# A change to a kernel

A Trainium2 kernel in Tile for eight cores. Each change is traced through the code before it is run; then its result is given, and at the end why.

## The inputs

From the reference program:

~~~python
kernel_name = 'mk_flamingo_gated_d1_seqx_r8_e623b3'
~~~

The reference program's inputs, by name, type and shape, before any split over the cores:

~~~text
x: bfloat16 [64, 128, 128]
ctx_1024: bfloat16 [64, 120, 128]
g_xattn: bfloat16 [1]
g_ffn: bfloat16 [1]
L0_xattn_W_out: bfloat16 [128, 128]
L0_xattn_b_out: bfloat16 [128]
L0_ffn_ln_w: bfloat16 [128]
L0_ffn_ln_b: bfloat16 [128]
L0_ffn_router_w: bfloat16 [128, 8]
L0_ffn_gate_w: bfloat16 [8, 128, 256]
L0_ffn_up_w: bfloat16 [8, 128, 256]
L0_ffn_down_w: bfloat16 [8, 256, 128]
L0_ffn_sh_gate: bfloat16 [128, 256]
L0_ffn_sh_up: bfloat16 [128, 256]
L0_ffn_sh_down: bfloat16 [256, 128]
~~~

## The kernel

This version passes the check below.

~~~python
import math
from contextlib import ExitStack
import concourse.bass as bass
from concourse import mybir
from concourse.libnrt import (
    PhysicalAddress,
    get_dma_mask_from_physical,
    logical_to_physical_core_id,
)
BF = mybir.dt.bfloat16
F32 = mybir.dt.float32
FR = mybir.dt.float32r
ALU = mybir.AluOpType
ACTF = mybir.ActivationFunctionType
AX = mybir.AxisListType
ET = mybir.EngineType
EPS = 1e-5
NC = 8
B = 8
S = 128
H = 128
K = 120
E = 8
CH = 2
BPC = B // CH
T = BPC * S
def input_shard_spec():
    ax = ("core_a", "core_b", "hbm")
    return {"x": (ax, None, None), "ctx_1024": (ax, None, None)}
def kernel(tc, ins, outs):
    with ExitStack() as ctx:
        _body(ctx, tc, ins, outs)
def _body(ctx, tc, ins, outs):
    nc = tc.nc
    out = outs[0]
    cst = ctx.enter_context(tc.sbuf_pool(name="cst", bufs=1))
    wk = ctx.enter_context(tc.sbuf_pool(name="wk", bufs=4))
    ps = ctx.enter_context(tc.psum_pool(name="ps", bufs=8))
    def bank(shape, dt, name):
        return ps.tile(shape, dt, name=name, tag="bank")
    xs, cs = [], []
    for p in range(4):
        xt = cst.tile([S, 2, H], BF, name=f"x{p}")
        ct = cst.tile([K, 2, H], BF, name=f"c{p}")
        nc.sync.dma_start(out=xt[:], in_=ins["x"][2 * p : 2 * p + 2].rearrange("b s h -> s b h"))
        nc.scalar.dma_start(out=ct[:], in_=ins["ctx_1024"][2 * p : 2 * p + 2].rearrange("b s h -> s b h"))
        xs.append(xt)
        cs.append(ct)
    def load(name, shape, src, dt=BF):
        t = cst.tile(shape, dt, name=name)
        nc.sync.dma_start(out=t[:], in_=src)
        return t
    wout = load("wout", [H, H], ins["L0_xattn_W_out"][:, :])
    gx = load("gx", [128, 1], ins["g_xattn"][:].partition_broadcast(128))
    gf = load("gf", [128, 1], ins["g_ffn"][:].partition_broadcast(128))
    bo = load("bo", [128, H], ins["L0_xattn_b_out"][:].partition_broadcast(128))
    lnw_b = load("lnwb", [H, 1], ins["L0_ffn_ln_w"][:].unsqueeze(1))
    lnb_b = load("lnbb", [H, 1], ins["L0_ffn_ln_b"][:].unsqueeze(1))
    rw = load("rw", [H, E], ins["L0_ffn_router_w"][:, :])
    gw = load("gw", [H, E, 256], ins["L0_ffn_gate_w"][:, :, :].rearrange("e h i -> h e i"))
    uw = load("uw", [H, E, 256], ins["L0_ffn_up_w"][:, :, :].rearrange("e h i -> h e i"))
    sg = load("sg", [H, 256], ins["L0_ffn_sh_gate"][:, :])
    su = load("su", [H, 256], ins["L0_ffn_sh_up"][:, :])
    sd = load("sd", [128, 2, H], ins["L0_ffn_sh_down"][:, :].rearrange("(k i) h -> i k h", k=2))
    dw = load("dw", [128, E, 2, H], ins["L0_ffn_down_w"][:, :, :].rearrange("e (k i) h -> i e k h", k=2))
    ident = cst.tile([128, 128], BF, name="ident")
    nc.gpsimd.memset(ident[:], 0.0)
    nc.gpsimd.affine_select(
        out=ident[:], in_=ident[:], pattern=[[-1, 128]], compare_op=ALU.not_equal, fill=1.0, base=0, channel_multiplier=1
    )
    nhalf = cst.tile([128, 8], F32, name="nhalf")
    nc.gpsimd.memset(nhalf[:], -0.5)
    tgx = cst.tile([128, 1], F32, name="tgx")
    tgf = cst.tile([128, 1], F32, name="tgf")
    nc.scalar.activation(tgx[:], gx[:], ACTF.Tanh)
    nc.scalar.activation(tgf[:], gf[:], ACTF.Tanh)
    lnw = cst.tile([128, 1], F32, name="lnw")
    lnb = cst.tile([128, 1], F32, name="lnb")
    nc.vector.tensor_copy(lnw[:], lnw_b[:])
    nc.vector.tensor_copy(lnb[:], lnb_b[:])
    bx = cst.tile([128, H], F32, name="bx")
    nc.vector.tensor_scalar(out=bx[:], in0=bo[:], scalar1=tgx[:], scalar2=None, op0=ALU.mult)
    wT_ps = bank([H, H], BF, "wT_ps")
    nc.tensor.transpose(wT_ps[:], wout[:], ident[:])
    wT = cst.tile([H, H], FR, name="wT")
    nc.vector.tensor_copy(wT[:], wT_ps[:])
    idr = cst.tile([128, 128], FR, name="idr")
    nc.vector.tensor_copy(idr[:], ident[:])
    idf = cst.tile([128, 128], F32, name="idf")
    nc.vector.tensor_copy(idf[:], ident[:])
    rwf = cst.tile([H, E], F32, name="rwf")
    nc.vector.tensor_copy(rwf[:], rw[:])
    xfT = [cst.tile([H, T], BF, name=f"xfT{c}") for c in range(CH)]
    base = [cst.tile([S, 2, H], F32, name=f"base{p}") for p in range(4)]
    wm = [cst.tile([S, 2, E], BF, name=f"wm{p}") for p in range(4)]
    def attention(p):
        xt, ct = xs[p], cs[p]
        st = wk.tile([S, 2, 6], F32, name="st")
        mv = wk.tile([S, 2, 2], F32, name="mv")
        xc = wk.tile([S, 2, H], FR, name="xc")
        for i in range(2):
            nc.vector.bn_stats(out=st[:, i, :], in_=xt[:, i, :])
            nc.vector.bn_aggr(out=mv[:, i, :], in_=st[:, i, :])
            nc.vector.tensor_scalar(out=xc[:, i, :], in0=xt[:, i, :], scalar1=mv[:, i, 0:1], scalar2=None, op0=ALU.subtract)
        ve = wk.tile([S, 2], F32, name="ve")
        rs = wk.tile([S, 2], F32, name="rs")
        nc.gpsimd.tensor_scalar(out=ve[:], in0=mv[:, :, 1], scalar1=EPS, scalar2=float(H), op0=ALU.add, op1=ALU.mult)
        nc.gpsimd.tensor_tensor(out=rs[:], in0=ve[:], in1=nhalf[:, 0:2], op=ALU.pow)
        xb = wk.tile([S, 2, H], F32, name="xb")
        nc.gpsimd.tensor_tensor(out=xb[:], in0=xt[:], in1=bx[:].unsqueeze(1).to_broadcast([S, 2, H]), op=ALU.add)
        cT_ps = bank([H, 2, K], BF, "cT_ps")
        xT_ps = bank([H, 2, S], FR, "xT_ps")
        for i in range(2):
            nc.tensor.transpose(cT_ps[:, i, :], ct[:, i, :], ident[0:K, 0:K])
        for i in range(2):
            nc.tensor.transpose(xT_ps[:, i, :], xc[:, i, :], idr[:])
        cT = wk.tile([H, 2, K], FR, name="cT")
        xT = wk.tile([H, 2, S], FR, name="xT")
        nc.scalar.copy(cT[:], cT_ps[:])
        nc.scalar.copy(xT[:], xT_ps[:])
        V_ps = bank([K, 2, H], F32, "V_ps")
        S_ps = bank([S, 2, K], F32, "S_ps")
        for i in range(2):
            nc.tensor.matmul(V_ps[:, i, :], cT[:, i, :], wT[:], start=True, stop=True)
        for i in range(2):
            nc.tensor.matmul(S_ps[:, i, :], xT[:, i, :], cT[:, i, :], start=True, stop=True)
        V = wk.tile([K, 2, H], FR, name="V")
        nc.scalar.mul(V[:], V_ps[:], tgx[0:K])
        mx = wk.tile([S, 2], F32, name="mx")
        nb = wk.tile([S, 2], F32, name="nb")
        nc.vector.reduce_max(mx[:], S_ps[:], axis=AX.X)
        nc.vector.scalar_tensor_tensor(out=nb[:], in0=mx[:], scalar=-1.0, in1=rs[:], op0=ALU.mult, op1=ALU.mult)
        P = wk.tile([S, 2, K], FR, name="P")
        den = wk.tile([S, 2], F32, name="den")
        for i in range(2):
            nc.scalar.activation(
                P[:, i, :], S_ps[:, i, :], ACTF.Exp, bias=nb[:, i : i + 1], scale=rs[:, i : i + 1], accum_out=den[:, i : i + 1]
            )
        PT_ps = bank([K, 2, S], FR, "PT_ps")
        for i in range(2):
            nc.tensor.transpose(PT_ps[:, i, :], P[:, i, :], idr[:])
        PT = wk.tile([K, 2, S], FR, name="PT")
        nc.vector.tensor_copy(PT[:], PT_ps[:])
        O_ps = bank([S, 2, H], F32, "O_ps")
        for i in range(2):
            nc.tensor.matmul(O_ps[:, i, :], PT[:, i, :], V[:, i, :], start=True, stop=True)
        rden = wk.tile([S, 2], F32, name="rden")
        nc.vector.reciprocal(rden[:], den[:])
        x1 = wk.tile([S, 2, H], F32, name="x1")
        st1 = wk.tile([S, 2, 6], F32, name="st1")
        mv1 = wk.tile([S, 2, 2], F32, name="mv1")
        for i in range(2):
            nc.vector.scalar_tensor_tensor(
                out=x1[:, i, :], in0=O_ps[:, i, :], scalar=rden[:, i : i + 1], in1=xb[:, i, :], op0=ALU.mult, op1=ALU.add
            )
            nc.vector.bn_stats(out=st1[:, i, :], in_=x1[:, i, :])
            nc.vector.bn_aggr(out=mv1[:, i, :], in_=st1[:, i, :])
        ve1 = wk.tile([S, 2, 2], F32, name="ve1")
        r1 = wk.tile([S, 2, 2], F32, name="r1")
        nc.gpsimd.tensor_scalar(out=ve1[:, 0, :], in0=mv1[:, :, 1], scalar1=1.0 + EPS, scalar2=EPS * EPS, op0=ALU.mult, op1=ALU.add)
        nc.gpsimd.tensor_scalar(out=ve1[:, 1, :], in0=mv1[:, :, 1], scalar1=EPS, scalar2=None, op0=ALU.add)
        nc.gpsimd.tensor_tensor(out=r1[:], in0=ve1[:], in1=nhalf[:, 0:4].rearrange("p (a b) -> p a b", a=2), op=ALU.pow)
        z = wk.tile([S, 2, H], F32, name="z")
        for i in range(2):
            nc.vector.tensor_scalar(
                out=z[:, i, :], in0=x1[:, i, :], scalar1=mv1[:, i, 0:1], scalar2=r1[:, 0, i : i + 1], op0=ALU.subtract, op1=ALU.mult
            )
        a1 = wk.tile([S, 2], F32, name="a1")
        b1 = wk.tile([S, 2], F32, name="b1")
        a2 = wk.tile([S, 2], F32, name="a2")
        nc.gpsimd.tensor_scalar(out=a1[:], in0=r1[:, 1, :], scalar1=tgf[:], scalar2=None, op0=ALU.mult)
        nc.gpsimd.tensor_tensor(out=b1[:], in0=a1[:], in1=mv1[:, :, 0], op=ALU.mult)
        nc.gpsimd.tensor_scalar(out=a2[:], in0=a1[:], scalar1=1.0, scalar2=None, op0=ALU.add)
        for i in range(2):
            nc.gpsimd.tensor_scalar(
                out=base[p][:, i, :], in0=x1[:, i, :], scalar1=a2[:, i : i + 1], scalar2=b1[:, i : i + 1], op0=ALU.mult, op1=ALU.subtract
            )
        zT_ps = bank([H, 2, S], F32, "zT_ps")
        for i in range(2):
            nc.tensor.transpose(zT_ps[:, i, :], z[:, i, :], idf[:])
        c, q = divmod(p, 2)
        xfs = xfT[c][:, q * 256 : (q + 1) * 256]
        xf32 = wk.tile([H, 256], F32, name="xf32")
        nc.scalar.activation(xf32[:], zT_ps[:].rearrange("h a s -> h (a s)"), ACTF.Identity, bias=lnb[:], scale=lnw[:])
        nc.gpsimd.tensor_copy(xfs, xf32[:])
        lg_ps = bank([S, 2, E], F32, "lg_ps")
        for i in range(2):
            nc.tensor.matmul(lg_ps[:, i, :], xf32[:, i * S : (i + 1) * S], rwf[:], start=True, stop=True)
        ml = wk.tile([S, 2], F32, name="ml")
        nc.vector.reduce_max(ml[:], lg_ps[:], axis=AX.X)
        th = wk.tile([S, 2], F32, name="th")
        nc.scalar.activation(th[:], ml[:], ACTF.Tanh, scale=0.5)
        oh = wk.tile([S, 2, E], F32, name="oh")
        nc.vector.tensor_tensor(out=oh[:], in0=lg_ps[:], in1=ml[:].unsqueeze(2).to_broadcast([S, 2, E]), op=ALU.is_equal)
        w = wk.tile([S, 2], F32, name="w")
        nc.vector.tensor_scalar(out=w[:], in0=th[:], scalar1=0.5, scalar2=0.5, op0=ALU.mult, op1=ALU.add)
        nc.vector.tensor_tensor(out=wm[p][:], in0=oh[:], in1=w[:].unsqueeze(2).to_broadcast([S, 2, E]), op=ALU.mult)
    res = [cst.tile([S, BPC, H], BF, name=f"res{c}") for c in range(CH)]
    def ffn(c):
        mw = []
        G = [bank([128, T], F32, f"G{k}") for k in range(2)]
        U = [bank([128, T], F32, f"U{k}") for k in range(2)]
        for e in range(E):
            m_ps = bank([128, T], F32, "m_ps")
            for j in range(BPC):
                nc.tensor.matmul(
                    m_ps[:, j * S : (j + 1) * S],
                    wm[2 * c + j // 2][:, j % 2, e : e + 1].to_broadcast([S, 128]),
                    ident[:],
                    start=True,
                    stop=True,
                )
            m = wk.tile([128, T], BF, name="m", bufs=10)
            nc.scalar.copy(m[:], m_ps[:])
            mw.append(m)
            xe = wk.tile([128, T], BF, name="xe")
            nc.vector.tensor_tensor(out=xe[:], in0=xfT[c][:], in1=m[:], op=ALU.mult)
            for k in range(2):
                nc.tensor.matmul(G[k][:], gw[:, e, k * 128 : (k + 1) * 128], xe[:], start=(e == 0), stop=(e == E - 1))
                nc.tensor.matmul(U[k][:], uw[:, e, k * 128 : (k + 1) * 128], xe[:], start=(e == 0), stop=(e == E - 1))
        hm = wk.tile([128, 2, T], BF, name="hm", bufs=2)
        for k in range(2):
            s = wk.tile([128, T], BF, name="s")
            nc.scalar.activation(s[:], G[k][:], ACTF.Silu)
            nc.vector.tensor_tensor(out=hm[:, k, :], in0=s[:], in1=U[k][:], op=ALU.mult)
        hs = wk.tile([128, 2, T], BF, name="hs", bufs=2)
        for k in range(2):
            g_ps = bank([128, T], F32, "g_ps")
            u_ps = bank([128, T], F32, "u_ps")
            nc.tensor.matmul(g_ps[:], sg[:, k * 128 : (k + 1) * 128], xfT[c][:], start=True, stop=True)
            nc.tensor.matmul(u_ps[:], su[:, k * 128 : (k + 1) * 128], xfT[c][:], start=True, stop=True)
            s = wk.tile([128, T], BF, name="s")
            nc.scalar.activation(s[:], g_ps[:], ACTF.Silu)
            nc.vector.tensor_tensor(out=hs[:, k, :], in0=s[:], in1=u_ps[:], op=ALU.mult)
        hes = []
        for e in range(E):
            he = wk.tile([128, 2, T], BF, name="he", bufs=10)
            for k in range(2):
                nc.vector.scalar_tensor_tensor(
                    out=he[:, k, :], in0=mw[e][:], scalar=0.0, in1=hm[:, k, :], op0=ALU.is_gt, op1=ALU.mult
                )
            hes.append(he)
        for j in range(BPC):
            Y = bank([S, H], F32, "Y")
            n = 0
            for k in range(2):
                nc.tensor.matmul(Y[:], hs[:, k, j * S : (j + 1) * S], sd[:, k, :], start=(n == 0), stop=False)
                n += 1
            for e in range(E):
                for k in range(2):
                    n += 1
                    nc.tensor.matmul(Y[:], hes[e][:, k, j * S : (j + 1) * S], dw[:, e, k, :], start=False, stop=(n == 18))
            nc.vector.scalar_tensor_tensor(
                out=res[c][:, j, :], in0=Y[:], scalar=tgf[:], in1=base[2 * c + j // 2][:, j % 2, :], op0=ALU.mult, op1=ALU.add
            )
    recv = [cst.tile([S, NC, BPC, H], BF, name=f"recv{c}") for c in range(CH)]
    def exchange(c, tcc):
        for arm in tc.SwitchCoreId([ET.Pool, ET.SP], n=128):
            rank = arm.logical % NC
            if rank == 0:
                total = 0
                for r in range(1, NC):
                    src = logical_to_physical_core_id(arm.logical + r, arm.node_id_4, trn_type="TRN2")
                    total += bin(get_dma_mask_from_physical(src, arm.pa.phys)).count("1")
                nc.sync.dma_start(
                    out=out[c * BPC : (c + 1) * BPC].rearrange("b s h -> s b h"), in_=res[c][:]
                )
                tcc.wait_entry_barrier(synchronizes=[recv[c][:]])
                tcc.wait_inc(tcc.sems[c], total, acquire=[recv[c][:]])
                for r in range(1, NC):
                    nc.sync.dma_start(
                        out=out[r * B + c * BPC : r * B + (c + 1) * BPC].rearrange("b s h -> s b h"), in_=recv[c][:, r]
                    )
            else:
                dst = logical_to_physical_core_id(arm.logical - rank, arm.node_id_4, trn_type="TRN2")
                pa = PhysicalAddress.from_phys(dst)
                tcc.remote_dma(
                    recv[c][:, rank],
                    res[c][:],
                    remote_sem=tcc.sems[c],
                    pid=pa.pnc,
                    routing_id=pa.rid,
                    dma_engine_mask=get_dma_mask_from_physical(arm.pa.phys, dst),
                )
    for p in range(4):
        attention(p)
    with tc.collective(replica_groups=[list(range(NC))], shared_outs=[r[:] for r in recv], sems=CH) as tcc:
        for c in range(CH):
            ffn(c)
            exchange(c, tcc)
~~~

## The check

Each version is built for the chip and then run in the instruction-level simulator with its race detector on. The run must end, and the outputs must be finite and agree with the reference within bounds. A version can fail by a data race, a semaphore race, a deadlock, NaN or inf, wrong values, a read of memory that it has not written, or a refusal by the build. The simulator fills memory that was never written with NaN and refuses most reads of bytes that still belong to an earlier tile. Tile gives a tile its slot at its first write; tiles of one tag take their slots in the order in which the code first writes them, while other ready work may be reordered; a deadlock over slots is found when the kernel is built.

## Change 1, to the kernel above

~~~diff
--- before.py
+++ after.py
@@ -51,11 +51,13 @@
         nc.sync.dma_start(out=t[:], in_=src)
         return t
     wout = load("wout", [H, H], ins["L0_xattn_W_out"][:, :])
-    gx = load("gx", [128, 1], ins["g_xattn"][:].partition_broadcast(128))
-    gf = load("gf", [128, 1], ins["g_ffn"][:].partition_broadcast(128))
+    gg = cst.tile([128, 2], BF, name="gg")
+    nc.gpsimd.dma_start(out=gg[:, 0:1], in_=ins["g_xattn"][:].partition_broadcast(128))
+    nc.gpsimd.dma_start(out=gg[:, 1:2], in_=ins["g_ffn"][:].partition_broadcast(128))
     bo = load("bo", [128, H], ins["L0_xattn_b_out"][:].partition_broadcast(128))
-    lnw_b = load("lnwb", [H, 1], ins["L0_ffn_ln_w"][:].unsqueeze(1))
-    lnb_b = load("lnbb", [H, 1], ins["L0_ffn_ln_b"][:].unsqueeze(1))
+    lnwb_b = cst.tile([128, 2], BF, name="lnwb_b")
+    nc.gpsimd.dma_start(out=lnwb_b[:, 0:1], in_=ins["L0_ffn_ln_w"][:].unsqueeze(1))
+    nc.gpsimd.dma_start(out=lnwb_b[:, 1:2], in_=ins["L0_ffn_ln_b"][:].unsqueeze(1))
     rw = load("rw", [H, E], ins["L0_ffn_router_w"][:, :])
     gw = load("gw", [H, E, 256], ins["L0_ffn_gate_w"][:, :, :].rearrange("e h i -> h e i"))
     uw = load("uw", [H, E, 256], ins["L0_ffn_up_w"][:, :, :].rearrange("e h i -> h e i"))
@@ -68,84 +70,98 @@
     nc.gpsimd.affine_select(
         out=ident[:], in_=ident[:], pattern=[[-1, 128]], compare_op=ALU.not_equal, fill=1.0, base=0, channel_multiplier=1
     )
-    nhalf = cst.tile([128, 8], F32, name="nhalf")
-    nc.gpsimd.memset(nhalf[:], -0.5)
-    tgx = cst.tile([128, 1], F32, name="tgx")
-    tgf = cst.tile([128, 1], F32, name="tgf")
-    nc.scalar.activation(tgx[:], gx[:], ACTF.Tanh)
-    nc.scalar.activation(tgf[:], gf[:], ACTF.Tanh)
-    lnw = cst.tile([128, 1], F32, name="lnw")
-    lnb = cst.tile([128, 1], F32, name="lnb")
-    nc.vector.tensor_copy(lnw[:], lnw_b[:])
-    nc.vector.tensor_copy(lnb[:], lnb_b[:])
+    idx = cst.tile([128, 3 * 128], FR, name="idx")
+    nc.gpsimd.memset(idx[:].bitcast(F32), 0.0)
+    nc.gpsimd.tensor_copy(idx[:, 128:256], ident[:])
+    idr = idx[:, 128:256]
+    idf = cst.tile([128, 128], F32, name="idf")
+    nc.gpsimd.tensor_copy(idf[:], ident[:])
+    g2 = cst.tile([128, 2], F32, name="g2")
+    nc.scalar.activation(g2[:], gg[:], ACTF.Exp, scale=2.0)
+    tg = cst.tile([128, 2], F32, name="tg")
+    nc.vector.tensor_scalar(out=g2[:], in0=g2[:], scalar1=1.0, scalar2=None, op0=ALU.add)
+    nc.vector.reciprocal(g2[:], g2[:])
+    nc.vector.tensor_scalar(out=tg[:], in0=g2[:], scalar1=-2.0, scalar2=1.0, op0=ALU.mult, op1=ALU.add)
+    tgx, tgf = tg[:, 0:1], tg[:, 1:2]
+    lnwb = cst.tile([128, 2], F32, name="lnwb")
+    nc.vector.tensor_copy(lnwb[:], lnwb_b[:])
+    lnw, lnb = lnwb[:, 0:1], lnwb[:, 1:2]
+    rwf = cst.tile([H, E], F32, name="rwf")
+    nc.vector.tensor_copy(rwf[:], rw[:])
     bx = cst.tile([128, H], F32, name="bx")
-    nc.vector.tensor_scalar(out=bx[:], in0=bo[:], scalar1=tgx[:], scalar2=None, op0=ALU.mult)
+    nc.vector.tensor_scalar(out=bx[:], in0=bo[:], scalar1=tgx, scalar2=None, op0=ALU.mult)
     wT_ps = bank([H, H], BF, "wT_ps")
     nc.tensor.transpose(wT_ps[:], wout[:], ident[:])
     wT = cst.tile([H, H], FR, name="wT")
     nc.vector.tensor_copy(wT[:], wT_ps[:])
-    idr = cst.tile([128, 128], FR, name="idr")
-    nc.vector.tensor_copy(idr[:], ident[:])
-    idf = cst.tile([128, 128], F32, name="idf")
-    nc.vector.tensor_copy(idf[:], ident[:])
-    rwf = cst.tile([H, E], F32, name="rwf")
-    nc.vector.tensor_copy(rwf[:], rw[:])
+    beps = cst.tile([128, 3], F32, name="beps")
+    nc.gpsimd.memset(beps[:, 0:1], H * EPS)
+    nc.gpsimd.memset(beps[:, 1:2], EPS * EPS)
+    nc.gpsimd.memset(beps[:, 2:3], EPS)
     xfT = [cst.tile([H, T], BF, name=f"xfT{c}") for c in range(CH)]
-    base = [cst.tile([S, 2, H], F32, name=f"base{p}") for p in range(4)]
+    base = [cst.tile([S, 2, H], FR, name=f"base{p}") for p in range(4)]
     wm = [cst.tile([S, 2, E], BF, name=f"wm{p}") for p in range(4)]
     def attention(p):
         xt, ct = xs[p], cs[p]
         st = wk.tile([S, 2, 6], F32, name="st")
         mv = wk.tile([S, 2, 2], F32, name="mv")
         xc = wk.tile([S, 2, H], FR, name="xc")
+        cT_ps = bank([H, 2, K], BF, "cT_ps")
+        for i in range(2):
+            nc.tensor.transpose(cT_ps[:, i, :], ct[:, i, :], ident[0:K, 0:K])
         for i in range(2):
             nc.vector.bn_stats(out=st[:, i, :], in_=xt[:, i, :])
             nc.vector.bn_aggr(out=mv[:, i, :], in_=st[:, i, :])
             nc.vector.tensor_scalar(out=xc[:, i, :], in0=xt[:, i, :], scalar1=mv[:, i, 0:1], scalar2=None, op0=ALU.subtract)
-        ve = wk.tile([S, 2], F32, name="ve")
+        cT = wk.tile([H, 2, K], FR, name="cT")
+        nc.scalar.copy(cT[:], cT_ps[:])
+        yield
+        xT_ps = bank([H, 2, S], FR, "xT_ps")
+        for i in range(2):
+            nc.tensor.transpose(xT_ps[:, i, :], xc[:, i, :], idr)
+        V_ps = bank([K, 2, H], F32, "V_ps")
+        for i in range(2):
+            nc.tensor.matmul(V_ps[:, i, :], cT[:, i, :], wT[:], start=True, stop=True)
         rs = wk.tile([S, 2], F32, name="rs")
-        nc.gpsimd.tensor_scalar(out=ve[:], in0=mv[:, :, 1], scalar1=EPS, scalar2=float(H), op0=ALU.add, op1=ALU.mult)
-        nc.gpsimd.tensor_tensor(out=rs[:], in0=ve[:], in1=nhalf[:, 0:2], op=ALU.pow)
+        nc.scalar.activation(rs[:], mv[:, :, 1], ACTF.Ln, scale=float(H), bias=beps[:, 0:1])
+        nc.scalar.activation(rs[:], rs[:], ACTF.Exp, scale=-0.5)
+        yield
+        xT = wk.tile([H, 2, S], FR, name="xT")
+        nc.scalar.copy(xT[:], xT_ps[:].bitcast(F32))
+        yield
+        S_ps = bank([S, 2, K], F32, "S_ps")
+        for i in range(2):
+            nc.tensor.matmul(S_ps[:, i, :], xT[:, i, :], cT[:, i, :], start=True, stop=True)
         xb = wk.tile([S, 2, H], F32, name="xb")
         nc.gpsimd.tensor_tensor(out=xb[:], in0=xt[:], in1=bx[:].unsqueeze(1).to_broadcast([S, 2, H]), op=ALU.add)
-        cT_ps = bank([H, 2, K], BF, "cT_ps")
-        xT_ps = bank([H, 2, S], FR, "xT_ps")
-        for i in range(2):
-            nc.tensor.transpose(cT_ps[:, i, :], ct[:, i, :], ident[0:K, 0:K])
-        for i in range(2):
-            nc.tensor.transpose(xT_ps[:, i, :], xc[:, i, :], idr[:])
-        cT = wk.tile([H, 2, K], FR, name="cT")
-        xT = wk.tile([H, 2, S], FR, name="xT")
-        nc.scalar.copy(cT[:], cT_ps[:])
-        nc.scalar.copy(xT[:], xT_ps[:])
-        V_ps = bank([K, 2, H], F32, "V_ps")
-        S_ps = bank([S, 2, K], F32, "S_ps")
-        for i in range(2):
-            nc.tensor.matmul(V_ps[:, i, :], cT[:, i, :], wT[:], start=True, stop=True)
-        for i in range(2):
-            nc.tensor.matmul(S_ps[:, i, :], xT[:, i, :], cT[:, i, :], start=True, stop=True)
         V = wk.tile([K, 2, H], FR, name="V")
-        nc.scalar.mul(V[:], V_ps[:], tgx[0:K])
+        nc.scalar.mul(V[:], V_ps[:], tg[0:K, 0:1])
+        yield
         mx = wk.tile([S, 2], F32, name="mx")
         nb = wk.tile([S, 2], F32, name="nb")
         nc.vector.reduce_max(mx[:], S_ps[:], axis=AX.X)
         nc.vector.scalar_tensor_tensor(out=nb[:], in0=mx[:], scalar=-1.0, in1=rs[:], op0=ALU.mult, op1=ALU.mult)
+        yield
         P = wk.tile([S, 2, K], FR, name="P")
         den = wk.tile([S, 2], F32, name="den")
         for i in range(2):
             nc.scalar.activation(
                 P[:, i, :], S_ps[:, i, :], ACTF.Exp, bias=nb[:, i : i + 1], scale=rs[:, i : i + 1], accum_out=den[:, i : i + 1]
             )
+        yield
         PT_ps = bank([K, 2, S], FR, "PT_ps")
         for i in range(2):
-            nc.tensor.transpose(PT_ps[:, i, :], P[:, i, :], idr[:])
+            nc.tensor.transpose(PT_ps[:, i, :], P[:, i, :], idr)
+        yield
         PT = wk.tile([K, 2, S], FR, name="PT")
         nc.vector.tensor_copy(PT[:], PT_ps[:])
-        O_ps = bank([S, 2, H], F32, "O_ps")
-        for i in range(2):
-            nc.tensor.matmul(O_ps[:, i, :], PT[:, i, :], V[:, i, :], start=True, stop=True)
         rden = wk.tile([S, 2], F32, name="rden")
         nc.vector.reciprocal(rden[:], den[:])
+        yield
+        O_ps = bank([S, 2, H], F32, "O_ps")
+        for i in range(2):
+            nc.tensor.matmul(O_ps[:, i, :], PT[:, i, :], V[:, i, :], start=True, stop=True)
+        yield
         x1 = wk.tile([S, 2, H], F32, name="x1")
         st1 = wk.tile([S, 2, 6], F32, name="st1")
         mv1 = wk.tile([S, 2, 2], F32, name="mv1")
@@ -155,47 +171,51 @@
             )
             nc.vector.bn_stats(out=st1[:, i, :], in_=x1[:, i, :])
             nc.vector.bn_aggr(out=mv1[:, i, :], in_=st1[:, i, :])
-        ve1 = wk.tile([S, 2, 2], F32, name="ve1")
+        yield
         r1 = wk.tile([S, 2, 2], F32, name="r1")
-        nc.gpsimd.tensor_scalar(out=ve1[:, 0, :], in0=mv1[:, :, 1], scalar1=1.0 + EPS, scalar2=EPS * EPS, op0=ALU.mult, op1=ALU.add)
-        nc.gpsimd.tensor_scalar(out=ve1[:, 1, :], in0=mv1[:, :, 1], scalar1=EPS, scalar2=None, op0=ALU.add)
-        nc.gpsimd.tensor_tensor(out=r1[:], in0=ve1[:], in1=nhalf[:, 0:4].rearrange("p (a b) -> p a b", a=2), op=ALU.pow)
+        nc.scalar.activation(r1[:, 0, :], mv1[:, :, 1], ACTF.Ln, scale=1.0 + EPS, bias=beps[:, 1:2])
+        nc.scalar.activation(r1[:, 1, :], mv1[:, :, 1], ACTF.Ln, bias=beps[:, 2:3])
+        nc.scalar.activation(r1[:], r1[:], ACTF.Exp, scale=-0.5)
+        yield
         z = wk.tile([S, 2, H], F32, name="z")
         for i in range(2):
             nc.vector.tensor_scalar(
                 out=z[:, i, :], in0=x1[:, i, :], scalar1=mv1[:, i, 0:1], scalar2=r1[:, 0, i : i + 1], op0=ALU.subtract, op1=ALU.mult
             )
-        a1 = wk.tile([S, 2], F32, name="a1")
+        yield
+        zT_ps = bank([H, 2, S], F32, "zT_ps")
+        for i in range(2):
+            nc.tensor.transpose(zT_ps[:, i, :], z[:, i, :], idf[:])
+        yield
+        c, q = divmod(p, 2)
+        xf32 = wk.tile([H, 256], F32, name="xf32")
+        nc.scalar.activation(xf32[:], zT_ps[:].rearrange("h a s -> h (a s)"), ACTF.Identity, bias=lnb, scale=lnw)
+        yield
+        nc.gpsimd.tensor_copy(xfT[c][:, q * 256 : (q + 1) * 256], xf32[:])
+        lg_ps = bank([S, 2, E], F32, "lg_ps")
+        for i in range(2):
+            nc.tensor.matmul(lg_ps[:, i, :], xf32[:, i * S : (i + 1) * S], rwf[:], start=True, stop=True)
+        yield
+        ml = wk.tile([S, 2], F32, name="ml")
+        nc.vector.reduce_max(ml[:], lg_ps[:], axis=AX.X)
+        oh = wk.tile([S, 2, E], F32, name="oh")
+        nc.vector.tensor_tensor(out=oh[:], in0=lg_ps[:], in1=ml[:].unsqueeze(2).to_broadcast([S, 2, E]), op=ALU.is_equal)
+        w = wk.tile([S, 2], F32, name="w")
+        nc.scalar.activation(w[:], ml[:], ACTF.Exp, scale=-1.0)
+        yield
+        nc.vector.tensor_scalar(out=w[:], in0=w[:], scalar1=1.0, scalar2=None, op0=ALU.add)
+        nc.vector.reciprocal(w[:], w[:])
+        nc.vector.tensor_tensor(out=wm[p][:], in0=oh[:], in1=w[:].unsqueeze(2).to_broadcast([S, 2, E]), op=ALU.mult)
+        a2 = wk.tile([S, 2], F32, name="a2")
         b1 = wk.tile([S, 2], F32, name="b1")
-        a2 = wk.tile([S, 2], F32, name="a2")
-        nc.gpsimd.tensor_scalar(out=a1[:], in0=r1[:, 1, :], scalar1=tgf[:], scalar2=None, op0=ALU.mult)
-        nc.gpsimd.tensor_tensor(out=b1[:], in0=a1[:], in1=mv1[:, :, 0], op=ALU.mult)
-        nc.gpsimd.tensor_scalar(out=a2[:], in0=a1[:], scalar1=1.0, scalar2=None, op0=ALU.add)
+        nc.gpsimd.tensor_scalar(out=a2[:], in0=r1[:, 1, :], scalar1=tgf, scalar2=None, op0=ALU.mult)
+        nc.gpsimd.tensor_tensor(out=b1[:], in0=a2[:], in1=mv1[:, :, 0], op=ALU.mult)
+        nc.gpsimd.tensor_scalar(out=a2[:], in0=a2[:], scalar1=1.0, scalar2=None, op0=ALU.add)
         for i in range(2):
             nc.gpsimd.tensor_scalar(
                 out=base[p][:, i, :], in0=x1[:, i, :], scalar1=a2[:, i : i + 1], scalar2=b1[:, i : i + 1], op0=ALU.mult, op1=ALU.subtract
             )
-        zT_ps = bank([H, 2, S], F32, "zT_ps")
-        for i in range(2):
-            nc.tensor.transpose(zT_ps[:, i, :], z[:, i, :], idf[:])
-        c, q = divmod(p, 2)
-        xfs = xfT[c][:, q * 256 : (q + 1) * 256]
-        xf32 = wk.tile([H, 256], F32, name="xf32")
-        nc.scalar.activation(xf32[:], zT_ps[:].rearrange("h a s -> h (a s)"), ACTF.Identity, bias=lnb[:], scale=lnw[:])
-        nc.gpsimd.tensor_copy(xfs, xf32[:])
-        lg_ps = bank([S, 2, E], F32, "lg_ps")
-        for i in range(2):
-            nc.tensor.matmul(lg_ps[:, i, :], xf32[:, i * S : (i + 1) * S], rwf[:], start=True, stop=True)
-        ml = wk.tile([S, 2], F32, name="ml")
-        nc.vector.reduce_max(ml[:], lg_ps[:], axis=AX.X)
-        th = wk.tile([S, 2], F32, name="th")
-        nc.scalar.activation(th[:], ml[:], ACTF.Tanh, scale=0.5)
-        oh = wk.tile([S, 2, E], F32, name="oh")
-        nc.vector.tensor_tensor(out=oh[:], in0=lg_ps[:], in1=ml[:].unsqueeze(2).to_broadcast([S, 2, E]), op=ALU.is_equal)
-        w = wk.tile([S, 2], F32, name="w")
-        nc.vector.tensor_scalar(out=w[:], in0=th[:], scalar1=0.5, scalar2=0.5, op0=ALU.mult, op1=ALU.add)
-        nc.vector.tensor_tensor(out=wm[p][:], in0=oh[:], in1=w[:].unsqueeze(2).to_broadcast([S, 2, E]), op=ALU.mult)
-    res = [cst.tile([S, BPC, H], BF, name=f"res{c}") for c in range(CH)]
+    res = [cst.tile([S, 2, 2, H], BF, name=f"res{c}") for c in range(CH)]
     def ffn(c):
         mw = []
         G = [bank([128, T], F32, f"G{k}") for k in range(2)]
@@ -218,11 +238,12 @@
             for k in range(2):
                 nc.tensor.matmul(G[k][:], gw[:, e, k * 128 : (k + 1) * 128], xe[:], start=(e == 0), stop=(e == E - 1))
                 nc.tensor.matmul(U[k][:], uw[:, e, k * 128 : (k + 1) * 128], xe[:], start=(e == 0), stop=(e == E - 1))
+            yield
         hm = wk.tile([128, 2, T], BF, name="hm", bufs=2)
         for k in range(2):
             s = wk.tile([128, T], BF, name="s")
             nc.scalar.activation(s[:], G[k][:], ACTF.Silu)
-            nc.vector.tensor_tensor(out=hm[:, k, :], in0=s[:], in1=U[k][:], op=ALU.mult)
+            nc.vector.scalar_tensor_tensor(out=hm[:, k, :], in0=U[k][:], scalar=tgf, in1=s[:], op0=ALU.mult, op1=ALU.mult)
         hs = wk.tile([128, 2, T], BF, name="hs", bufs=2)
         for k in range(2):
             g_ps = bank([128, T], F32, "g_ps")
@@ -231,7 +252,8 @@
             nc.tensor.matmul(u_ps[:], su[:, k * 128 : (k + 1) * 128], xfT[c][:], start=True, stop=True)
             s = wk.tile([128, T], BF, name="s")
             nc.scalar.activation(s[:], g_ps[:], ACTF.Silu)
-            nc.vector.tensor_tensor(out=hs[:, k, :], in0=s[:], in1=u_ps[:], op=ALU.mult)
+            nc.vector.scalar_tensor_tensor(out=hs[:, k, :], in0=u_ps[:], scalar=tgf, in1=s[:], op0=ALU.mult, op1=ALU.mult)
+            yield
         hes = []
         for e in range(E):
             he = wk.tile([128, 2, T], BF, name="he", bufs=10)
@@ -240,20 +262,27 @@
                     out=he[:, k, :], in0=mw[e][:], scalar=0.0, in1=hm[:, k, :], op0=ALU.is_gt, op1=ALU.mult
                 )
             hes.append(he)
-        for j in range(BPC):
-            Y = bank([S, H], F32, "Y")
-            n = 0
-            for k in range(2):
-                nc.tensor.matmul(Y[:], hs[:, k, j * S : (j + 1) * S], sd[:, k, :], start=(n == 0), stop=False)
-                n += 1
-            for e in range(E):
+        Y = bank([S, 2, 2, H], F32, "Y")
+        for q in range(2):
+            for t in range(2):
+                for i in range(2):
+                    o = 128 + t - 128 * i
+                    nc.tensor.matmul(
+                        Y[:, q, t, :], idx[:, o : o + 255 : 2], base[2 * c + q][:, i, :], start=(i == 0), stop=False
+                    )
+                n = 0
+                sl = slice(q * 256 + t, q * 256 + 256, 2)
                 for k in range(2):
-                    n += 1
-                    nc.tensor.matmul(Y[:], hes[e][:, k, j * S : (j + 1) * S], dw[:, e, k, :], start=False, stop=(n == 18))
-            nc.vector.scalar_tensor_tensor(
-                out=res[c][:, j, :], in0=Y[:], scalar=tgf[:], in1=base[2 * c + j // 2][:, j % 2, :], op0=ALU.mult, op1=ALU.add
-            )
-    recv = [cst.tile([S, NC, BPC, H], BF, name=f"recv{c}") for c in range(CH)]
+                    nc.tensor.matmul(Y[:, q, t, :], hs[:, k, sl], sd[:, k, :], start=False, stop=False)
+                for e in range(E):
+                    for k in range(2):
+                        n += 1
+                        nc.tensor.matmul(Y[:, q, t, :], hes[e][:, k, sl], dw[:, e, k, :], start=False, stop=(n == 16))
+        nc.scalar.copy(res[c][:], Y[:])
+        yield
+    recv = [cst.tile([S, 2, NC, 2 * H], BF, name=f"recv{c}") for c in range(CH)]
+    ovf = out[:, :, :].flatten().rearrange("(r c q p f) -> c p r q f", r=NC, c=CH, q=2, p=128)
+    ov = [ovf[c] for c in range(CH)]
     def exchange(c, tcc):
         for arm in tc.SwitchCoreId([ET.Pool, ET.SP], n=128):
             rank = arm.logical % NC
@@ -262,29 +291,36 @@
                 for r in range(1, NC):
                     src = logical_to_physical_core_id(arm.logical + r, arm.node_id_4, trn_type="TRN2")
                     total += bin(get_dma_mask_from_physical(src, arm.pa.phys)).count("1")
-                nc.sync.dma_start(
-                    out=out[c * BPC : (c + 1) * BPC].rearrange("b s h -> s b h"), in_=res[c][:]
-                )
+                nc.sync.dma_start(out=ov[c][:, 0], in_=res[c][:].rearrange("p q t h -> p q (t h)"))
                 tcc.wait_entry_barrier(synchronizes=[recv[c][:]])
                 tcc.wait_inc(tcc.sems[c], total, acquire=[recv[c][:]])
-                for r in range(1, NC):
-                    nc.sync.dma_start(
-                        out=out[r * B + c * BPC : r * B + (c + 1) * BPC].rearrange("b s h -> s b h"), in_=recv[c][:, r]
-                    )
+                for q in range(2):
+                    nc.sync.dma_start(out=ov[c][:, 1:NC, q], in_=recv[c][:, q, 1:NC])
             else:
                 dst = logical_to_physical_core_id(arm.logical - rank, arm.node_id_4, trn_type="TRN2")
                 pa = PhysicalAddress.from_phys(dst)
                 tcc.remote_dma(
-                    recv[c][:, rank],
-                    res[c][:],
+                    recv[c][:, :, rank],
+                    res[c][:].rearrange("p q t h -> p q (t h)"),
                     remote_sem=tcc.sems[c],
                     pid=pa.pnc,
                     routing_id=pa.rid,
                     dma_engine_mask=get_dma_mask_from_physical(arm.pa.phys, dst),
                 )
-    for p in range(4):
-        attention(p)
+    def run(jobs):
+        step = 0
+        live = [[start, g] for start, g in jobs]
+        while live:
+            for j in list(live):
+                if step >= j[0]:
+                    try:
+                        next(j[1])
+                    except StopIteration:
+                        live.remove(j)
+            step += 1
+    run([(3 * p, attention(p)) for p in range(4)])
     with tc.collective(replica_groups=[list(range(NC))], shared_outs=[r[:] for r in recv], sems=CH) as tcc:
         for c in range(CH):
-            ffn(c)
+            for _ in ffn(c):
+                pass
             exchange(c, tcc)
~~~

### Trace

1. Hunks in order.
 - Gates and layer-norm vectors load as columns of `gg` and `lnwb_b` through the gpsimd queue.
 - `idx` [128,384] FR replaces `idr`; `idf` moves to gpsimd; tanh becomes an Exp form; `lnwb` and `rwf` move; `beps` replaces `nhalf`; `base` becomes FR.
 - `attention` becomes a generator with yields; `pow` becomes Ln plus Exp; the router weight becomes Exp plus reciprocal.
 - `ffn` becomes a generator; `tgf` is folded into `hm` and `hs`; `base` enters Y by matmul; there is one Y bank per c, with permuted tokens.
 - `res` and `recv` are reshaped, `ov` views the output, and the exchange uses the new layouts.
 - `run` interleaves the four attentions at starts 0, 3, 6 and 9.

2. Are all new constants written before use? The two DMAs fill `gg[:, 0:1]` and `gg[:, 1:2]`, all of what the Exp reads. `lnwb_b` is [128,2] with H=128, so its two columns are full. `beps` columns 0, 1 and 2 each have a memset. `idx` is zeroed over 384 columns, then 128:256 takes `ident`, which was written just above. `g2` and `tg` are written before `tgx` is read by `bx`. Nothing is read unwritten.

3. Gate algebra: exp(2g), plus 1, reciprocal, times -2 plus 1 gives 1-2/(exp(2g)+1), which is tanh(g). The router: `w = exp(-ml)`, plus 1, reciprocal gives sigmoid(ml), equal to the old 0.5*tanh(ml/2)+0.5.

4. Norm algebra. `rs`: Ln(128*var + 128*EPS), then Exp with scale -0.5, gives (128(var+EPS))^-0.5, as before. `r1[:,0]`: Ln((1+EPS)*var + EPS²); `r1[:,1]`: Ln(var+EPS); one Exp over the whole tile finishes both. Both halves are written before that Exp. The Ln arguments stay positive through their bias, so no NaN comes from there. `a2` holds r1*tgf, `b1` takes it times the mean, and only afterwards does `a2` gain 1. `base = x1*a2 - b1` is unchanged, and Tile tracks the in-place write after read.

5. Could interleaving exhaust the tag `bank`? By stage within one attention: stage 0 writes `cT_ps` and copies it out; stage 1 writes `xT_ps` and `V_ps`; stage 2 frees xT; stage 3 writes `S_ps` and frees V; stage 5 frees S; PT lives 6-7, O 8-9, zT 12-13, lg 14-15.
 First trip, step 0: only p=0, one bank. Step 3: p=0 at stage 3, p=1 at stage 0. Step 10: the four stand at 10, 7, 4 and 1; live banks are PT of p=1 until copied, S of p=2, xT and V of p=3: four. Step 12: stages 12, 9, 6, 3: zT, O, PT, S and V, at most five. Last, step 25: p=3 at stage 16, none live.
 Even under strict rotation, does tile n-8 have its readers before tile n's first write? V lives from stage 1 to 3; in that span the others add at most one tile each plus its own S, so at most four follow it, below eight. S, from 3 to 5, sees no more. No cycle of slots appears.

6. Pool `wk`: each attention tag is created once per p, four in all, against `bufs=4`. No reuse occurs, so interleaving cannot make one p wait on another. ffn names (`m`, `xe`, `hm`, `s`, `hs`, `he`) do not collide with attention's. `s` has four requests per ffn, each read immediately afterwards.

7. ffn banks: first writes run `m_ps`, G0, U0, G1, U1, then seven more `m_ps`, then g/u pairs, then Y. The G and U banks stay live over the expert loop, four plus the rotating `m_ps`: if slots rotate, `m_ps` of e=4 (ninth tile) takes the first `m_ps`, already copied, but e=5 would follow G0, still open. Does this differ from before? The order of G, U and `m_ps` is untouched in the diff and the language describes slots from a free pool; the freed `m_ps` slots serve. Y now needs one bank instead of four, after everything else.

8. Does Y fit and accumulate? [S,2,2,H] F32 is 512*4 = 2048 bytes, exactly one bank. Each (q,t) group runs alone: `start=(i == 0)` opens, i=1 adds, two `hs`, then sixteen `hes` products, with `n` reset per group and stop at 16. The next group's start clears the written bits of the whole bank, which would harm only an open group; the Trainium skill's PSUM page says bits and not data are cleared. The first group is complete by then, and PE writes land in issue order. Nothing is added to a finished quarter.

9. The selector by numbers. i=0,t=0: o=128, columns 128..382; column 128+2m holds its one at partition 2m, so row m below 64 gets base token 2m and the rest zero. i=1,t=0: o=0, one at partition 2m-128, rows 64..127. t=1, i=0: o=129, last column 383, inside 384. So row m holds token 2m+t. `sl` starts at q*256+t with step 2 to q*256+256: 128 columns, the same token. The K dimension is 128 on both operands. Uninitialised columns would be a read of unwritten memory, but the memset of `idx` covers them.

10. `tgf` folded: `hm = U*tgf*s`, `hs = u*tgf*s`; the masked `he` is linear in `hm`. Y equals base + tgf*(old Y). Each instruction has one PSUM tensor input, as the PSUM page requires. `base` rounds to FR, a smaller loss than the bf16 `res` that follows.

11. Operand legality. `base` and the middle of `idx` are written with FR outputs on gpsimd, from SBUF only; no gpsimd operand is PSUM. The zero memset is through `bitcast(F32)`, and zero is exact in any rounding. Would the builder object to an FR matmul fed partly by an F32 view? The printed lines do not show such a test, and the Trainium skill does not say. This remains a residual risk. `xT_ps[:].bitcast(F32)` keeps size and the output is FR. The strided stationary steps 8 bytes from a 4-byte-aligned start.

12. Output mapping. 8*2*2*128*256 = 1,048,576 elements, equal to 64*128*128. For r, c, q: offset r*131072 + c*65536 + q*32768 + p*256 + t*128 + h; token 2p+t of the batch pair c*4+2q. This matches xfT's columns, which place batch i at i*128. `ov[c][:, 0]` is [128,2,256], as is the rearranged `res`. `ov[c][:, 1:NC, q]` and `recv[c][:, q, 1:NC]` are both [128,7,256].

13. Exchange: `recv[c][:, :, rank]` is [128,2,256], matching its source. Senders 1..7 write disjoint slices; root reads 1..7 only after `wait_inc(..., total, acquire=...)`. `total` sums the mask bits, unchanged by the strided shape. Slot 0 stays unwritten and unread. Entry barrier kept. No race found.

14. `run`: each generator is advanced to StopIteration, so every tail stage is emitted before the ffn; `for _ in ffn(c): pass` drains the last yield before `exchange`. Loop variables are generator-local, so interleaving does not mix them.

15. Weighing: no fault is established. The riskiest new access is the strided `idx[:, o : o + 255 : 2]`, closed by the full memset and the maximum column 383. A builder objection to the FR operands is the main remaining doubt. The forecast is a pass.

Verdict before the run: it passes the check (chance of passing: 80 in 100).

### Result

The version was refused by the build.

~~~text
AssertionError: expected contiguous dims after the partition dim: ap=[[4096, 128], [2048, 2], [1, 256]]
~~~

## Trying a fix

The message rejects an access pattern whose dimensions after the partition do not form one run: partition step 4096 with count 128, then step 2048 with count 2, then 256 unit-step elements. That is `recv[c][:, :, rank]`, the destination of `tcc.remote_dma`. The change declares `recv` as `[S, 2, NC, 2 * H]`, so a row holds 2*8*256 = 4096 elements and the two q blocks of one rank lie 8*256 = 2048 apart, with the other ranks between them. The send needs a step of 256 there. Putting NC before q gives each rank one run of 512 elements and keeps one send per rank, so `total` still holds. The root's local read must swap its indices too. The source, `res[c]`, is already contiguous per partition.

~~~diff
--- before.py
+++ after.py
@@ -281,5 +281,5 @@
         nc.scalar.copy(res[c][:], Y[:])
         yield
-    recv = [cst.tile([S, 2, NC, 2 * H], BF, name=f"recv{c}") for c in range(CH)]
+    recv = [cst.tile([S, NC, 2, 2 * H], BF, name=f"recv{c}") for c in range(CH)]
     ovf = out[:, :, :].flatten().rearrange("(r c q p f) -> c p r q f", r=NC, c=CH, q=2, p=128)
     ov = [ovf[c] for c in range(CH)]
@@ -296,10 +296,10 @@
                 tcc.wait_inc(tcc.sems[c], total, acquire=[recv[c][:]])
                 for q in range(2):
-                    nc.sync.dma_start(out=ov[c][:, 1:NC, q], in_=recv[c][:, q, 1:NC])
+                    nc.sync.dma_start(out=ov[c][:, 1:NC, q], in_=recv[c][:, 1:NC, q])
             else:
                 dst = logical_to_physical_core_id(arm.logical - rank, arm.node_id_4, trn_type="TRN2")
                 pa = PhysicalAddress.from_phys(dst)
                 tcc.remote_dma(
-                    recv[c][:, :, rank],
+                    recv[c][:, rank],
                     res[c][:].rearrange("p q t h -> p q (t h)"),
                     remote_sem=tcc.sems[c],
~~~

`recv[c][:, rank]` becomes [128, 2, 256] with steps 256 and 1, one run of 512 elements like the source. The root reads [128, 7, 256] with a rank step of 512, matching `ov[c][:, 1:NC, q]`, and the tile keeps its size. The refusal came at the exchange, after the code of the attentions and the first ffn had been recorded. What it may still hide is a slot deadlock at scheduling, a late objection to the float32r operands, or wrong values. A pass is likelier. Chance of passing: 81 in 100.

The patched version passed the check.

The run confirms that the one-run destination builds and that send, root read and output mapping agree within the check's bounds; the patched version was not run on a chip. The patch cures the fault for the check and adds no order. It gives up only the q-outermost layout of `recv`, so the root's local read takes 256-element pieces 512 apart. No other printed `remote_dma` needs mending.

## Why change 1 failed

The rule that decides the case is the builder's, and it comes from the message: the refused kind of operand must be one contiguous run after the partition dimension. The only printed call that takes this operand is `tcc.remote_dma`. The root's local copies stay strided and build. Before the change, `recv[c][:, rank]` on `[S, NC, BPC, H]` was one run of 4·128 = 512 elements, which protected the send.

On a chip. The build refuses this version, so no program exists and nothing reaches a chip.

The trace in hindsight. Step 13 looked at the refused operand and closed it on the wrong test. It checked that `recv[c][:, :, rank]` is [128,2,256], "matching its source", and that the mask bit total was "unchanged by the strided shape". It saw the stride and did not ask whether a remote DMA accepts one; the operand's steps and counts were not written out. Step 15 then named the strided `idx` read as the riskiest new access and the FR operands as the main doubt, and so left the remote destination out of the weighing.

Printed code gave the contrast: the first kernel's destination and its source `res[c][:]` were each one run per partition, and the diff moves the rank dimension inside q. Writing out the steps shows that the change is the first to give `remote_dma` a split row. The assert's text itself is not in the printed code, so the contrast could raise a doubt but not prove a refusal.

The doubt in step 11, FR operands for a matmul, is answered by the patched version, which keeps those lines and passes. Steps 8, 9 and 12, on which the values rest, hold on recount.

To carry over. When a change reorders the dimensions of a tile that `remote_dma` writes, write out each operand's steps and counts after the partition dim and check that they form one contiguous run; equal shapes are not enough.
